# Start-up order of the statistics for elements 2 and 3, the read order of the t/tb products, and the engine that drains the second half of the output

A Trainium2 kernel in raw Bass, reviewed for correctness before it was run.

## The reference

~~~python
import numpy as np
import jax
import jax.numpy as jnp
def _softmax(x, axis=-1):
    return jax.nn.softmax(x, axis=axis)
def _gelu(x):
    return jax.nn.gelu(x, approximate=True)
def _silu(x):
    return jax.nn.silu(x)
def _sigmoid(x):
    return jax.nn.sigmoid(x)
def _layernorm(x, axis=-1, eps=1e-05):
    m = jnp.mean(x, axis=axis, keepdims=True)
    v = jnp.var(x, axis=axis, keepdims=True)
    return (x - m) / jnp.sqrt(v + eps)
def _scatter_add(tgt, idx, src, axis=0):
    return tgt.at[idx].add(src)
def _segment_sum(src, seg, n):
    return jax.ops.segment_sum(src, seg, n)
kernel_name = 'mk_conv_preact_d1_conv_nhwc16_r2_6c1e6b'
def setup_inputs(seed: int=0):
    np.random.seed(seed)
    _w = jnp.asarray
    def _rec_inputs():
        import jax
        import jax.numpy as jnp
        _gk = jax.random.key(seed)
        x = -0.0002928 + 1 * jax.random.normal(jax.random.fold_in(_gk, 1), (8, 256, 32, 16), jnp.float32)
        return x
    x = _rec_inputs()
    def _L0_conv_setup():
        import jax, jax.numpy as jnp
        import numpy as np
        B, S, C_IN, M = (8, 256, 32, 16)
        C_OUT, N_HEADS = (32, 8)
        C_H = C_OUT * N_HEADS
        def _mv_linear(x, W, b):
            return jnp.einsum('oc,bscm->bsom', W, x) + b[None, None, :, None]
        key = jax.random.key(seed)
        ks = jax.random.split(key, 9)
        scale = 0.02
        return {'x': jax.random.normal(ks[0], (B, S, C_IN, M), dtype=jnp.float32), 'Wq': jax.random.normal(ks[1], (C_H, C_IN), dtype=jnp.float32) * scale, 'bq': jnp.zeros((C_H,), dtype=jnp.float32), 'Wk': jax.random.normal(ks[2], (C_H, C_IN), dtype=jnp.float32) * scale, 'bk': jnp.zeros((C_H,), dtype=jnp.float32), 'Wv': jax.random.normal(ks[3], (C_H, C_IN), dtype=jnp.float32) * scale, 'bv': jnp.zeros((C_H,), dtype=jnp.float32), 'Wo': jax.random.normal(ks[4], (C_OUT, C_H), dtype=jnp.float32) * scale, 'bo': jnp.zeros((C_OUT,), dtype=jnp.float32)}
    _L0_conv_all = _L0_conv_setup()
    _L0_conv_in = {k: v for k, v in _L0_conv_all.items() if k in ('Wq', 'bq', 'Wk', 'bk', 'Wv', 'bv', 'Wo', 'bo')}
    del _L0_conv_all
    return {'x': x, 'L0_conv_Wq': _L0_conv_in['Wq'], 'L0_conv_bq': _L0_conv_in['bq'], 'L0_conv_Wk': _L0_conv_in['Wk'], 'L0_conv_bk': _L0_conv_in['bk'], 'L0_conv_Wv': _L0_conv_in['Wv'], 'L0_conv_bv': _L0_conv_in['bv'], 'L0_conv_Wo': _L0_conv_in['Wo'], 'L0_conv_bo': _L0_conv_in['bo']}
def reference(x, L0_conv_Wq, L0_conv_bq, L0_conv_Wk, L0_conv_bk, L0_conv_Wv, L0_conv_bv, L0_conv_Wo, L0_conv_bo):
    import jax
    import jax.numpy as jnp
    def _L0_conv_ref(x, Wq, bq, Wk, bk, Wv, bv, Wo, bo):
        import jax, jax.numpy as jnp
        import numpy as np
        B, S, C_IN, M = (8, 256, 32, 16)
        C_OUT, N_HEADS = (32, 8)
        C_H = C_OUT * N_HEADS
        def _mv_linear(x, W, b):
            return jnp.einsum('oc,bscm->bsom', W, x) + b[None, None, :, None]
        Q = _mv_linear(x, Wq, bq)
        K = _mv_linear(x, Wk, bk)
        V = _mv_linear(x, Wv, bv)
        Vp = jnp.transpose(V, (0, 3, 1, 2))
        Kt = jnp.transpose(K, (0, 3, 1, 2))
        Qp = jnp.transpose(Q, (0, 3, 2, 1))
        QK = Qp @ Kt
        A = jax.nn.softmax(QK, axis=-1)
        out = jnp.einsum('bmcC,bmsC->bsCm', A, Vp)
        return _mv_linear(out, Wo, bo)
    def _gn(v, G=8, eps=1e-05):
        B_, H_, W_, C_ = v.shape
        g = v.reshape(B_, H_, W_, G, C_ // G)
        m = jnp.mean(g, axis=(1, 2, 4), keepdims=True)
        s = jnp.var(g, axis=(1, 2, 4), keepdims=True)
        return ((g - m) / jnp.sqrt(s + eps)).reshape(v.shape)
    def _ln_c(v, eps=1e-06):
        m = jnp.mean(v, axis=-1, keepdims=True)
        s = jnp.var(v, axis=-1, keepdims=True)
        return (v - m) / jnp.sqrt(s + eps)
    def _ln_t(v, eps=1e-05):
        m = jnp.mean(v, axis=-1, keepdims=True)
        s = jnp.var(v, axis=-1, keepdims=True)
        return (v - m) / jnp.sqrt(s + eps)
    def _to_tokens(v):
        B_, H_, W_, C_ = v.shape
        return v.reshape(B_, H_ * W_, C_)
    def _from_tokens(t, like):
        return t.reshape(like.shape)
    x = x + _L0_conv_ref(_gn(x), L0_conv_Wq, L0_conv_bq, L0_conv_Wk, L0_conv_bk, L0_conv_Wv, L0_conv_bv, L0_conv_Wo, L0_conv_bo)
    return x
_drawn_inputs = setup_inputs
def setup_inputs(seed=0):
    import zlib
    import numpy as np
    out = dict(_drawn_inputs(seed))
    spreads = {'L0_conv_bq': (0.0, 0.388),
     'L0_conv_bk': (0.0, 0.338),
     'L0_conv_bv': (0.0, 0.1),
     'L0_conv_bo': (0.0, 0.1)}
    factors = {'L0_conv_Wq': 8.0, 'L0_conv_Wk': 3.111}
    for name, (base, spread) in spreads.items():
        noise = np.random.default_rng([zlib.crc32(name.encode()), seed]).standard_normal(out[name].shape)
        drawn = base * np.exp(spread * noise) if base else spread * noise
        out[name] = jnp.asarray(drawn.astype(out[name].dtype))
    for name, factor in factors.items():
        out[name] = (out[name] * factor).astype(out[name].dtype)
    return out
~~~

## The kernel before

This version passed the check below.

Parts that the change does not touch are left out, as marked.

~~~python
import numpy as np
from contextlib import ExitStack
import concourse.bass as bass
from concourse import mybir
B, S, C, M = 8, 256, 32, 16
CH = 256
G = 8
P = 128
Q = P // C
T = M // Q
SC = S // P
HC = CH // P
PER_GROUP = S * C * (M // G)
EPS = 1e-5
NP = 3
ST = NP * (C + 1)
NS = 4
SLOTS = 16
GROUPS = 4
AHEAD = 3
LEAD = 2
DIAG = 0
PICK = DIAG + C
LOMASK = PICK + M
OWN = LOMASK + 1
NCONST = OWN + Q
XS = 5
PE_AT = dict(sums2=1, rows=1, mean=3, sums3=3, y23=4, a=5, t=7, gram=10, sums0=10, gsums=12, weights=13, sums1=13,
             variance=15, y01=15)
DVE_AT = dict(variance=0, invert3=1, groups=2, mean=4, acc=4, y23=5, invert0=6, a=6, t0=8, tb=9, t1=9, t2=10, t3=11,
              invert1=11, gram=13, weights=14, invert2=13, trace=14)
ACT_AT = dict(y01=0)
def shape_constants():
    p = np.arange(P)
    k = np.zeros((P, NCONST), np.float32)
    k[p, DIAG + p % C] = 1.0
    for m in range(M):
        k[C * (m % Q) + m // Q, PICK + m] = 1.0
    k[1:2 * C:2, LOMASK] = -1.0
    k[NP * C + 1, LOMASK] = -1.0
    k[p, OWN + p // C] = 1.0
    return k
def build(nc, x_rows, x_cols, wq_stack, wk_rep, bk_rep, wv, wo, bv, bo_rep, consts, y_cols):
    f32 = mybir.dt.float32
    f32r = mybir.dt.float32r
    ALU = mybir.AluOpType
    ACT = mybir.ActivationFunctionType
    AX = mybir.AxisListType
    ctx = ExitStack()
    with ctx:
        def sb(name, shape, dt=f32):
            return ctx.enter_context(nc.sbuf_tensor(name, shape, dt))
        def bank(name):
            return ctx.enter_context(nc.psum_tensor(name, [P, 512], f32))
        def sem(name):
            return ctx.enter_context(nc.semaphore(name))
# ... lines 57 to 196 left out
        def ts_of(k):
            return range(0, T) if k < B - 1 else range(0, 2) if k == B - 1 else range(2, T)
        def yb_of(j):
            return 2 if j == B - 1 else j % 2
        block = ctx.enter_context(nc.Block())
        @block.sync
        def _(sp):
# ... lines 204 to 233 left out
            def store(j):
                sp.wait_ge(y01_read, j + 1)
                sp.wait_ge(y23_read, j + 1)
                sp.dma_start(y_cols[j], yb[:, yb_of(j), :, :]).then_inc(y_stored[j % 2], 16)
            load_rows(0)
            load_rows(1)
            sp.wait_ge(mean_done, 1)
            load_rows(2)
            sp.wait_ge(hi_done, 1)
# ... lines 243 to 265 left out
            sp.wait_ge(y01_read, B)
            sp.dma_start(y_cols[B - 1, :, 0:2, :], yb[:, 2, 0:2, :]).then_inc(end_stored, 16)
            sp.wait_ge(y23_read, B)
            sp.dma_start(y_cols[B - 1, :, 3:4, :], yb[:, 2, 3:4, :]).then_inc(end_stored, 16)
            sp.wait_ge(y_stored[0], 16 * 4)
            sp.wait_ge(y_stored[1], 16 * 3)
            sp.wait_ge(end_stored, 48)
        @block.tensor
        def _(pe):
            def keep_warm(n):
                for _ in range(n):
                    nc.tensor.matmul(bz[:, 0:P], idle[:, :], idle[:, :], start=True, stop=True)
            def sum_rows(j):
                pe.wait_ge(xs_loaded[j], 16)
                if j >= 2:
                    pe.wait_ge(vare_done, 1 if j == 2 else j)
                for ch in range(SC):
                    for hf in range(2):
# ... lines 284 to 287 left out
                mm.then_inc(part_mm, 1)
            def mean(j):
                pe.wait_ge(part_done, j + 1)
                for hf in range(2):
                    mm = nc.tensor.matmul(stat_bank(j)[:, 4 * hf:4 * hf + 4], mean_m[:, hf, :], part[:, :],
                                          start=True, stop=True)
                mm.then_inc(mean_mm, 1)
            def gram_of(j):
                pe.wait_ge(mean_done, j + 1)
                pe.wait_ge(centred, j + 1)
                if j == 0:
                    pe.wait_ge(centred_by_dve, 1)
                if j >= 3:
                    pe.wait_ge(t_done, 4 * (j - 1) + 2)
                for t in range(T):
                    for ch in range(SC):
                        for q in range(Q):
                            mm = nc.tensor.matmul(stat_bank(j)[C * q:C * q + C, C * t:C * t + C],
                                                  xc[:, j % 2, ch, Q * t + q, 0:C], xc[:, j % 2, ch, Q * t + q, 0:C],
                                                  start=(ch == 0), stop=(ch == SC - 1))
                mm.then_inc(gram_mm, 1)
            def sums_of(j):
                for q in range(Q):
                    for ch in range(SC):
                        for t in range(T):
                            mm = nc.tensor.matmul(stat_bank(j)[C * t:C * t + C, T * C + q:T * C + q + 1],
                                                  xc[:, j % 2, ch, Q * t + q, 0:C],
                                                  xc[:, j % 2, ch, Q * t + q, C:C + 1],
                                                  start=(ch == 0), stop=(ch == SC - 1))
                mm.then_inc(sums_mm, 1)
            def variance(j):
                pe.wait_ge(gram_done, j + 1)
                pe.wait_ge(trace_done, j + 1)
                if j == 0:
                    pe.wait_ge(set_blocks, 2)
                if j == 2:
                    pe.wait_ge(t_done, 4 + 2)
                for k in range(2):
                    mm = nc.tensor.matmul(stat_bank(j)[:, T * k:T * (k + 1)], half_m[:, k, :], trace[:, :],
                                          start=True, stop=True)
                if j == 0:
                    for k in range(2):
                        for q in range(Q):
                            mm = nc.tensor.matmul(stat_bank(j)[C * q:C * q + C, 8 + k:9 + k],
                                                  half_m[:, k, C * q:C * q + C], trace[:, q:q + 1],
                                                  start=True, stop=True)
                mm.then_inc(var_mm, 1)
            def t_product(j):
                pe.wait_ge(gnorm_done, j + 1)
                if j == 1:
                    pe.wait_ge(gram_done, 3)
                    pe.wait_ge(tb_done, 1)
                elif j >= 2:
                    pe.wait_ge(t_done, 4 * j)
                    after(pe, a_done, j - 2)
                    after(pe, y01_read, j - 3)
                    after(pe, y23_read, j - 3)
                    pe.wait_ge(mean_done, min(j + 2, B))
                    pe.wait_ge(vare_done, j + 1)
                for q in range(Q):
                    mm = nc.tensor.matmul(t_places(j)[q], gnorm[C * q:C * q + C, :, :].rearrange("p t c -> p (t c)"),
                                          wk_sb[C * q:C * q + C, :], start=True, stop=True)
                mm.then_inc(t_mm, 1)
# ... lines 351 to 354 left out
            def score(n):
                b, s = n // SLOTS, n % SLOTS
                tt, h, q = s // 8, s // 4 % 2, s % 4
                if b == 0 and tt == 0:
                    pe.wait_ge(first_stacked[q], 32)
                else:
                    pe.wait_ge(stacked[b % 2][q], 32 * (b // 2 + 1))
                pe.wait_ge(bias_stacked[b % 2], 32 * (b // 2 + 1))
                after(pe, exped, n - NS + 1)
                nc.tensor.matmul(s_bank[q][:, :], wq_st[:, P * h:P * h + P],
                                 stack[:, b % 2, q, 2 * tt:2 * tt + 2, :].rearrange("p t n -> p (t n)"),
                                 start=True, stop=True).then_inc(scores, 1)
            def column_sums(b, g):
                tt, h = g // 2, g % 2
                pe.wait_ge(inverted, GROUPS * b + g + 1)
                if g == 0:
                    after(pe, acc_read, b)
                    if b == 0:
                        pe.wait_ge(vare_done, 2)
                pe.wait_ge(t_done, 4 * min(b + 3, B) - 3)
                opens, closes = (0,), (GROUPS - 1,)
                if b == B - 1:
# ... lines 377 to 379 left out
                for i in range(2):
                    t = 2 * tt + i
                    for q in range(Q):
                        at = 2 * P * t + C * (2 * q + h)
                        mm = nc.tensor.matmul(acc[C * q:C * q + C, 0:CH], recip[:, at:at + C],
                                              e_sb[:, 4 * g + q, i, :],
                                              start=(g in opens and i == 0), stop=(g in closes and i == 1))
                mm.then_inc(summed, 1)
            def a_columns(k):
                pe.wait_ge(acc_read, k + 1)
                if k < B:
                    pe.wait_ge(t_done, 4 * min(k + 3, B) - 1)
                    after(pe, beff_done, k)
                else:
                    pe.wait_ge(t_done, 4 * B - 2)
                ms = slice(Q * ts_of(k)[0], Q * (ts_of(k)[-1] + 1))
                for h in range(HC):
# ... lines 397 to 399 left out
            def weights(k):
# ... lines 401 to 405 left out
                if k < B:
                    pe.wait_ge(t_done, 4 * min(k + 4, B) - 1)
                if k == 0:
                    pe.wait_ge(set_out, 1)
# ... lines 410 to 415 left out
                for h in range(HC):
                    for kind in range(2):
                        for q in range(Q):
                            a_of = aT[:, h, :] if kind == 0 else aR[:, h, 1, :]
                            a_of = a_of.rearrange("p (t q) -> p t q", q=Q)[:, ts[0]:ts[-1] + 1, q]
                            mm = nc.tensor.matmul(dst[C * q:C * q + C, P:P + n], (wobv, wowv)[kind][:, h, :], a_of,
                                                  start=(h == 0 and kind == 0), stop=(h == HC - 1 and kind == 1))
                mm.then_inc(w_mm, 1)
            def y_half(k, ts, dst, done):
                j = element_of(k)
                pe.wait_ge(beff_done, k + 1)
                pe.wait_ge(xT_loaded[j], 16)
                if k < B:
                    pe.wait_ge(t_done, 4 * min(k + 4, B))
                    after(pe, y01_read, k if ts[0] == 0 else k + 1)
                    after(pe, y23_read, min(k, B - 1))
                for i, t in enumerate(ts):
                    for q in range(Q):
                        mm = nc.tensor.matmul(dst[C * q:C * q + C, S * i:S * i + S], wf[C * q:C * q + C, t, :],
                                              xT[C * q:C * q + C, j, t, :], start=True, stop=True)
                mm.then_inc(done, 1)
            def element(b):
                last = b == B - 1
                for s in range(SLOTS):
                    n = SLOTS * b + s
                    if n + AHEAD < SLOTS * B:
                        score(n + AHEAD)
                    if b == 0:
                        if s == 0:
                            t_product(1)
                            tb_product(1)
                        if s == 3:
                            variance(2)
                        if s == 5:
                            sum_rows(3)
                        if s == 7:
                            mean(3)
                        if s == 9:
                            t_product(2)
                            tb_product(2)
                        if s == 11:
                            column_sums(0, 0)
                        if s == 12:
                            gram_of(3)
                        if s == 13:
                            column_sums(0, 1)
                            sums_of(3)
                        if s == 15:
                            variance(3)
                        continue
                    if s == PE_AT["sums2"]:
                        column_sums(b - 1, 2)
                    if b + 3 < B and s == PE_AT["rows"]:
                        sum_rows(b + 3)
                    if b + 3 < B and s == PE_AT["mean"]:
                        mean(b + 3)
                    if s == PE_AT["sums3"]:
                        column_sums(b - 1, 3)
                    if b >= 2 and s == PE_AT["y23"]:
                        y_half(b - 2, (2, 3), bz, y23_mm)
                    if s == PE_AT["a"]:
                        a_columns(b - 1)
                    if b + 2 < B and s == PE_AT["t"]:
                        t_product(b + 2)
                        tb_product(b + 2)
                    if b + 3 < B and s == PE_AT["gram"]:
                        gram_of(b + 3)
                    if s == (6 if last else PE_AT["sums0"]):
                        column_sums(b, 0)
                    if b + 3 < B and s == PE_AT["gsums"]:
                        sums_of(b + 3)
                    if s == (9 if last else PE_AT["sums1"]):
                        column_sums(b, 1)
                    if s == (10 if last else PE_AT["weights"]):
                        weights(b - 1)
                    if b + 3 < B and s == PE_AT["variance"]:
                        variance(b + 3)
                    if s == (11 if last else PE_AT["y01"]):
                        y_half(b - 1, (0, 1), bz, y01_mm)
                    if last and s == 12:
                        a_columns(B - 1)
                        y_half(B - 2, (2, 3), bx, y23_mm)
                    if last and s == 13:
                        column_sums(B - 1, 2)
                    if last and s == 15:
                        weights(B - 1)
            pe.wait_ge(set_idle, 1)
# ... lines 503 to 506 left out
            pe.wait_ge(set_blocks, 1)
            mean(0)
            sum_rows(1)
            keep_warm(3)
            mean(1)
            pe.wait_ge(set_zeros, 1)
            gram_of(0)
            sums_of(0)
            keep_warm(3)
            variance(0)
            keep_warm(2)
            pe.wait_ge(wk_loaded, 16)
            t_product(0)
            tb_product(0)
            gram_of(1)
            sums_of(1)
            sum_rows(2)
            keep_warm(8)
            variance(1)
            mean(2)
            keep_warm(4)
            pe.wait_ge(wq_done, 1)
            pe.wait_ge(t_done, 4)
            score(0)
            score(1)
            gram_of(2)
            sums_of(2)
            score(2)
            for b in range(B):
                element(b)
            column_sums(B - 1, GROUPS - 1)
            y_half(B - 1, (0, 1), bz, y01_mm)
            a_columns(B)
            weights(B)
            y_half(B, (2,), s_bank[0], y01_mm)
            y_half(B, (3,), s_bank[1], y23_mm)
        @block.vector
        def _(dve):
            def sum_groups(j):
# ... lines 546 to 548 left out
            def read_mean(j):
                dve.wait_ge(mean_mm, j + 1)
                nc.vector.tensor_copy(nm[:, j, :], stat_bank(j)[:, 0:G]).then_inc(mean_done, 1)
            def read_gram(j):
                dve.wait_ge(sums_mm, j + 1)
                after(dve, gnorm_done, j)
                after(dve, ssum_done, j)
                nc.vector.tensor_copy(gram[:, :], stat_bank(j)[:, 0:T * C + T]).then_inc(gram_done, 1)
            def sum_diagonal(j):
                dve.wait_ge(diag_done, j + 1)
                nc.vector.tensor_reduce(trace[:, :], gdiag[:, :, :], op=ALU.add, axis=AX.X).then_inc(trace_done, 1)
            def read_variance(j):
                dve.wait_ge(var_mm, j + 1)
                n = 10 if j == 0 else 8
                nc.vector.tensor_scalar(vare[:, j, 0:n], stat_bank(j)[:, 0:n], EPS, None, ALU.add
                                        ).then_inc(vare_done, 1)
# ... lines 565 to 569 left out
                last.then_inc(rs2_done, 1)
            def read_t(j, t):
                dve.wait_ge(t_mm, j + 1)
                dve.wait_ge(ssum_done, j + 1)
                after(dve, lo_done, 2 * j)
                nc.vector.scalar_tensor_tensor(t_sb[:, 1 + t, :], bk_sb[:, :], ssum[:, t:t + 1], t_places(j)[t],
                                               ALU.mult, ALU.add).then_inc(t_done, 1)
            def read_tb(j):
                dve.wait_ge(tb_mm, j + 1)
                after(dve, lo_done, 2 * j)
# ... lines 580 to 586 left out
            def invert(b, g):
                tt, h = g // 2, g % 2
                dve.wait_ge(exped, SLOTS * b + 4 * (g + 1))
                if b == 0 and g == 0:
                    dve.wait_ge(set_recip, 1)
                places = recip[:, :].rearrange("p (t k) -> p t k", t=T)[:, 2 * tt:2 * tt + 2, C * h:2 * P:2 * C]
                nc.vector.reciprocal(places, rowsum[:, g, :, :]).then_inc(inverted, 1)
            def read_acc(k):
                dve.wait_ge(summed, GROUPS * (k + 1) if k < B - 1 else GROUPS * (B - 1) + 2 * (k - B + 2))
                after(dve, a_mm, k)
                nc.vector.tensor_copy(a_sb[:, :], acc[:, 0:CH]).then_inc(acc_read, 1)
            def read_a(k):
                dve.wait_ge(a_mm, k + 1)
# ... lines 600 to 604 left out
            def read_weights(k):
# ... lines 606 to 609 left out
                if k < B:
                    after(dve, y01_read, k)
                    after(dve, y23_read, k)
                nc.vector.tensor_tensor(wf[:, ts[0]:ts[-1] + 1, :], src[:, 0:n * C].rearrange("p (t c) -> p t c", t=n),
                                        diag_m[:, None, :].to_broadcast([P, n, C]), ALU.add).then_inc(wf_done, 1)
                nc.vector.tensor_scalar(beff[:, ts[0]:ts[-1] + 1], src[:, P:P + n], bo_sb[:, 0:1], None, ALU.add
                                        ).then_inc(beff_done, 1)
            def read_y23(k, dst):
                j = element_of(k)
                ts = (2, 3) if k < B else (3,)
                n = len(ts)
                dve.wait_ge(y23_mm, min(k + 1, B))
                if k < B - 1:
                    after(dve, y_stored[j % 2], 16 * (j // 2))
                dve.wait_ge(beff_done, k + 1)
                nc.vector.tensor_tensor(yb[:, yb_of(j), ts[0]:ts[-1] + 1, :],
                                        dst[:, 0:S * n].rearrange("p (i s) -> p i s", i=n),
                                        beff[:, ts[0]:ts[-1] + 1, None].to_broadcast([P, n, S]), ALU.add
                                        ).then_inc(y23_read, 1)
            def element(b):
                last = b == B - 1
                for s in range(SLOTS):
                    n = SLOTS * b + s
                    if n + LEAD < SLOTS * B:
                        maximum(n + LEAD)
                    if b == 0:
                        if s == 0:
                            read_t(1, 0)
                        if s == 1:
                            read_tb(1)
                            read_t(1, 1)
                        if s == 2:
                            read_t(1, 2)
                        if s == 3:
                            read_t(1, 3)
                        if s == 4:
                            read_variance(2)
                        if s == 6:
                            sum_groups(3)
                        if s == 7:
                            read_mean(3)
                        if s == 9:
                            invert(0, 0)
                        if s == 10:
                            read_t(2, 0)
                            read_tb(2)
                        if s == 11:
                            read_t(2, 1)
                        if s == 12:
                            read_t(2, 2)
                            invert(0, 1)
                        if s == 13:
                            read_t(2, 3)
                            read_gram(3)
                        if s == 14:
                            invert(0, 2)
                        if s == 15:
                            sum_diagonal(3)
                        continue
                    if b + 2 < B and s == DVE_AT["variance"]:
                        read_variance(b + 2)
                    if s == DVE_AT["invert3"]:
                        invert(b - 1, 3)
                    if b + 3 < B and s == DVE_AT["groups"]:
                        sum_groups(b + 3)
                    if b + 3 < B and s == DVE_AT["mean"]:
                        read_mean(b + 3)
                    if s == DVE_AT["acc"]:
                        read_acc(b - 1)
                    if b >= 2 and s == DVE_AT["y23"]:
                        read_y23(b - 2, bz)
                    if s == (5 if last else DVE_AT["invert0"]):
                        invert(b, 0)
                    if s == DVE_AT["a"]:
                        read_a(b - 1)
                    if b + 2 < B:
                        if s == DVE_AT["t0"]:
                            read_t(b + 2, 0)
                        if s == DVE_AT["tb"]:
                            read_tb(b + 2)
                        if s == DVE_AT["t1"]:
                            read_t(b + 2, 1)
                        if s == DVE_AT["t2"]:
                            read_t(b + 2, 2)
                        if s == DVE_AT["t3"]:
                            read_t(b + 2, 3)
                    if s == (8 if last else DVE_AT["invert1"]):
                        invert(b, 1)
                    if b + 3 < B and s == DVE_AT["gram"]:
                        read_gram(b + 3)
                    if last and s == 10:
                        read_acc(B - 1)
                    if s == (11 if last else DVE_AT["weights"]):
                        read_weights(b - 1)
                    if s == (12 if last else DVE_AT["invert2"]):
                        invert(b, 2)
                    if last and s == 13:
                        read_a(B - 1)
                        read_y23(B - 2, bx)
                    if b + 3 < B and s == DVE_AT["trace"]:
                        sum_diagonal(b + 3)
            def centre(j, chunks, done):
                dve.wait_ge(mean_done, j + 1)
                after(dve, sums_mm, j - 1)
                shift = nm[:, j, :, None, None].to_broadcast([P, G, M // G, C])
# ... lines 715 to 718 left out
                last.then_inc(done, 1)
            def diagonal_first(j):
                dve.wait_ge(k_loaded, 16)
                dve.wait_ge(sums_mm, j + 1)
# ... lines 723 to 726 left out
            def gnorm_first():
                dve.wait_ge(rs2_done, 1)
                dve.wait_ge(gram_done, 1)
                nc.vector.tensor_tensor(gnorm[:, :, :], gram[:, 0:T * C].rearrange("p (t c) -> p t c", t=T),
                                        rs2[:, :, None].to_broadcast([P, T, C]),
                                        ALU.mult).then_inc(gnorm_done, 1)
            def low_first(first, count, high, low):
                rows = slice(first, first + count)
                dve.wait_ge(high, 1 if first < 3 else 2)
                nc.vector.tensor_tensor(t_parts[:, 0, 1, rows, :], t_sb[:, rows, :], t_parts[:, 0, 0, rows, :].bitcast(f32),
                                        ALU.subtract).then_inc(low, 1)
            nc.vector.memset(ones[:, :], 1.0).then_inc(set_ones, 1)
# ... lines 739 to 750 left out
            read_mean(1)
            diagonal_first(0)
            sum_diagonal(0)
            read_gram(0)
            read_variance(0)
            gnorm_first()
            dve.wait_ge(bk_loaded, 16)
            dve.wait_ge(set_zeros, 1)
            read_t(0, 0)
            read_t(0, 1)
            read_tb(0)
            low_first(1, 2, hi_done, lo_done)
            low_first(0, 1, bias_hi_done, bias_lo_done)
            dve.wait_ge(wq_hi_done, 1)
            nc.vector.scalar_tensor_tensor(wq_st[:, :], wq_hi[:, :].bitcast(f32), k_sb[0:ST, LOMASK:LOMASK + 1],
                                           wq_raw[:, :], ALU.mult, ALU.add).then_inc(wq_done, 1)
            read_gram(1)
            read_t(0, 2)
            read_t(0, 3)
            dve.wait_ge(t_done, 4)
            nc.vector.tensor_copy(t_parts[:, 0, 0, 3:5, :], t_sb[:, 3:5, :]).then_inc(hi_done, 1)
            low_first(3, 2, hi_done, lo_done)
            sum_diagonal(1)
            sum_groups(2)
            read_variance(1)
            read_mean(2)
            maximum(0)
            dve.wait_ge(centred, 2)
            dve.wait_ge(xs_loaded[2], 16)
            centre(2, (0, 1), centred)
            maximum(1)
            diagonal_first(2)
            read_gram(2)
            sum_diagonal(2)
            dve.wait_ge(w_loaded, 16 * 4)
            nc.vector.tensor_reduce(wv_sum[:, :], wv_sb[:, :, :], op=ALU.add, axis=AX.X).then_inc(wv_sum_done, 1)
            for b in range(B):
                element(b)
            def scale_wo_last(k):
                ms = slice(Q * ts_of(k)[0], Q * (ts_of(k)[-1] + 1))
                n = ms.stop - ms.start
                dve.wait_ge(a_done, k + 1)
                dve.wait_ge(woR_done, 1)
                nc.vector.tensor_tensor(ws[:, :, ms, :], woR[:, :, :, :],
                                        aT[:, :, ms, None].to_broadcast([P, HC, n, C]), ALU.mult
                                        ).then_inc(ws_done, 1)
# ... lines 797 to 804 left out
            read_weights(B)
            read_y23(B, s_bank[1])
        @block.scalar
        def _(act):
            def exponentials(n):
                b, s = n // SLOTS, n % SLOTS
                g, q = s // 4, s % 4
                act.wait_ge(maxed, n + 1)
                if q == 0:
                    after(act, summed, GROUPS * (b - 1) + g + 1)
                for i in range(2):
                    last = nc.scalar.activation(e_sb[:, s, i, :], s_bank[q][:, CH * i:CH * i + CH], ACT.Exp,
                                                bias=negmax[:, q, i:i + 1], accum_out=rowsum[:, g, i, q:q + 1])
                last.then_inc(exped, 1)
            def read_y01(k):
                j = element_of(k)
                ts, src = ((0, 1), bz) if k < B else ((2,), s_bank[0])
                act.wait_ge(y01_mm, k + 1)
                act.wait_ge(beff_done, k + 1)
                if k < B - 1:
                    after(act, y_stored[j % 2], 16 * (j // 2))
                for i, t in enumerate(ts):
                    last = nc.scalar.activation(yb[:, yb_of(j), t, :], src[:, S * i:S * i + S], ACT.Identity,
                                                bias=beff[:, t:t + 1])
                last.then_inc(y01_read, 1)
            act.dma_start(k_sb[:, :], consts).then_inc(k_loaded, 16)
            nc.scalar.preload_act_table(ACT.Exp)
            act.wait_ge(xs_loaded[0], 16)
            act.dma_start(wk_sb[:, :], wk_rep).then_inc(wk_loaded, 16)
            act.dma_start(wq_raw[:, :], wq_stack).then_inc(wq_loaded, 16)
            act.dma_start(bk_sb[:, :], bk_rep).then_inc(bk_loaded, 16)
            for dst, src in ((bv_sb, bv), (bo_sb, bo_rep)):
                act.dma_start(dst[:, :], src).then_inc(w_loaded, 16)
            for dst, src in ((wo_sb, wo), (wv_sb, wv)):
                act.dma_start(dst[:, :, :], src.rearrange("(h p) c -> p h c", p=P)).then_inc(w_loaded, 16)
            act.wait_ge(wq_loaded, 16)
            nc.scalar.activation(wq_hi[:, :], wq_raw[:, :], ACT.Copy).then_inc(wq_hi_done, 1)
            def high_first(first, count, done):
                rows = slice(first, first + count)
                nc.scalar.activation(t_parts[:, 0, 0, rows, :], t_sb[:, rows, :], ACT.Copy).then_inc(done, 1)
            act.wait_ge(t_done, 2)
            high_first(1, 2, hi_done)
            act.wait_ge(tb_done, 1)
            high_first(0, 1, bias_hi_done)
            act.wait_ge(lo_done, 1)
            for q in range(Q):
                act.dma_start(stack[2 * C:3 * C, 0, q, 0:2, :].bitcast(f32),
                              t_parts[C * q:C * q + C, 0, 1, 1:3, :].bitcast(f32)).then_inc(first_stacked[q], 16)
                if q == 0:
                    act.wait_ge(bias_lo_done, 1)
                    act.dma_start(stack[NP * C + 2:ST, 0].bitcast(f32), t_parts[0:M, 0, 1, 0, :].bitcast(f32)
                                  ).then_inc(bias_stacked[0], 16)
            for b in range(B):
                for s in range(SLOTS):
                    exponentials(SLOTS * b + s)
                    if b >= 2 and s == ACT_AT["y01"]:
                        read_y01(b - 2)
                    if b == B - 1 and s == 12:
                        read_y01(B - 2)
            read_y01(B - 1)
            read_y01(B)
            act.wait_ge(y01_read, B + 1)
            act.dma_start(y_cols[B - 1, :, 2:3, :], yb[:, 2, 2:3, :]).then_inc(end_stored, 16)
        @block.gpsimd
        def _(pool):
            def centre_rows(j, chunks=range(SC)):
                pool.wait_ge(mean_done, j + 1)
                pool.wait_ge(xs_loaded[j], 16)
                after(pool, sums_mm, j - 1)
                for ch in chunks:
# ... lines 875 to 879 left out
            def diagonal(j):
                pool.wait_ge(gram_done, j + 1)
                after(pool, trace_done, j)
                nc.gpsimd.tensor_tensor(gdiag[:, :, :], gram[:, 0:T * C].rearrange("p (t c) -> p t c", t=T),
                                        diag_m[:, None, :].to_broadcast([P, T, C]), ALU.mult
                                        ).then_inc(diag_done, 1)
            def normalise(j):
                pool.wait_ge(rs2_done, j + 1)
                pool.wait_ge(gram_done, j + 1)
                after(pool, t_mm, j)
                nc.gpsimd.tensor_tensor(gnorm[:, :, :], gram[:, 0:T * C].rearrange("p (t c) -> p t c", t=T),
# ... lines 891 to 895 left out
            def deviations(j):
                if j == 0:
                    pool.wait_ge(vare_done, 1)
                    nc.gpsimd.tensor_tensor(rs[:, :], vare[:, 0, 8:10], power[:, 0:2], ALU.pow).then_inc(rs_done, 1)
                    pool.wait_ge(rs_done, 1)
                    pool.wait_ge(gram_done, 1)
                    nc.gpsimd.tensor_tensor(ssum[:, :].rearrange("p (k i) -> p k i", k=2),
                                            gram[:, T * C:T * C + T].rearrange("p (k i) -> p k i", k=2),
                                            rs[:, :, None].to_broadcast([P, 2, 2]), ALU.mult).then_inc(ssum_done, 1)
                else:
                    inverse_all(j)
                    pool.wait_ge(rs_all_done, j + 1)
                    pool.wait_ge(gram_done, j + 1)
                    after(pool, sblk_done, j)
                    after(pool, t_done, 4 * j)
                    for q in range(Q):
                        rows = slice(C * q, C * q + C)
# ... lines 913 to 928 left out
            def parts(j, first, count):
                rows = slice(first, first + count)
                pool.wait_ge(t_done, 4 * j + (2 if first == 0 else 4))
                if first == 0:
                    pool.wait_ge(tb_done, j + 1)
# ... lines 934 to 937 left out
                    if j == 2:
                        for q in range(Q):
                            pool.wait_ge(first_stacked[q], 32)
                nc.gpsimd.tensor_copy(t_parts[:, j % 2, 0, rows, :], t_sb[:, rows, :]).then_inc(hi_done, 1)
                pool.wait_ge(hi_done, 2 * j + (1 if first == 0 else 2))
                nc.gpsimd.tensor_tensor(t_parts[:, j % 2, 1, rows, :], t_sb[:, rows, :],
                                        t_parts[:, j % 2, 0, rows, :].bitcast(f32), ALU.subtract).then_inc(lo_done, 1)
            def scale_wo(k):
                j = element_of(k)
# ... lines 947 to 1007 left out
def kernel(x, L0_conv_Wq, L0_conv_bq, L0_conv_Wk, L0_conv_bk, L0_conv_Wv, L0_conv_bv, L0_conv_Wo, L0_conv_bo):
# ... lines 1009 to 1012 left out
    arrays = {
# ... lines 1014 to 1021 left out
        "bo_rep": np.tile(bo, Q)[:, None],
# ... lines 1023 to 1026 left out
    args = [nc.dram_tensor(name, a.shape, mybir.dt.from_np(a.dtype), kind="ExternalInput").ap()
            for name, a in arrays.items()]
    y = nc.dram_tensor("y_cols", (B, P, T, S), mybir.dt.float32, kind="ExternalOutput").ap()
# ... lines 1030 to 1033 left out
~~~

## The change

The change shortens the path to the first scores of element 1. It issues `t_product(1)` at once and moves the gram and sums of element 2 behind it and the variance of element 2 from slot 3 to slot 5, with element 3's steps shifted by one or two slots. In steady state VectorE reads `t1` before `tb`, so that the next gram can start sooner, and `column_sums(b, 0)` is issued ahead of that gram. The `y23` evacuation moves from VectorE to ScalarE for elements 0 to 5, to relieve VectorE.

~~~diff
--- before.py
+++ after.py
@@ -26,11 +26,11 @@
 NCONST = OWN + Q
 XS = 5
 PE_AT = dict(sums2=1, rows=1, mean=3, sums3=3, y23=4, a=5, t=7, gram=10, sums0=10, gsums=12, weights=13, sums1=13,
              variance=15, y01=15)
-DVE_AT = dict(variance=0, invert3=1, groups=2, mean=4, acc=4, y23=5, invert0=6, a=6, t0=8, tb=9, t1=9, t2=10, t3=11,
+DVE_AT = dict(variance=0, invert3=1, groups=2, mean=4, acc=4, invert0=6, a=6, t0=8, t1=8, tb=9, t2=10, t3=11,
               invert1=11, gram=13, weights=14, invert2=13, trace=14)
-ACT_AT = dict(y01=0)
+ACT_AT = dict(y01=0, y23=4)
 def shape_constants():
     p = np.arange(P)
     k = np.zeros((P, NCONST), np.float32)
     k[p, DIAG + p % C] = 1.0
@@ -296,9 +296,9 @@
                 pe.wait_ge(mean_done, j + 1)
                 pe.wait_ge(centred, j + 1)
                 if j == 0:
                     pe.wait_ge(centred_by_dve, 1)
-                if j >= 3:
+                if j >= 2:
                     pe.wait_ge(t_done, 4 * (j - 1) + 2)
                 for t in range(T):
                     for ch in range(SC):
                         for q in range(Q):
@@ -319,10 +319,8 @@
                 pe.wait_ge(gram_done, j + 1)
                 pe.wait_ge(trace_done, j + 1)
                 if j == 0:
                     pe.wait_ge(set_blocks, 2)
-                if j == 2:
-                    pe.wait_ge(t_done, 4 + 2)
                 for k in range(2):
                     mm = nc.tensor.matmul(stat_bank(j)[:, T * k:T * (k + 1)], half_m[:, k, :], trace[:, :],
                                           start=True, stop=True)
                 if j == 0:
@@ -334,9 +332,9 @@
                 mm.then_inc(var_mm, 1)
             def t_product(j):
                 pe.wait_ge(gnorm_done, j + 1)
                 if j == 1:
-                    pe.wait_ge(gram_done, 3)
+                    pe.wait_ge(mean_done, 3)
                     pe.wait_ge(tb_done, 1)
                 elif j >= 2:
                     pe.wait_ge(t_done, 4 * j)
                     after(pe, a_done, j - 2)
@@ -443,32 +441,37 @@
                     if b == 0:
                         if s == 0:
                             t_product(1)
                             tb_product(1)
+                        if s == 2:
+                            gram_of(2)
                         if s == 3:
+                            sums_of(2)
+                        if s == 5:
                             variance(2)
-                        if s == 5:
+                        if s == 7:
                             sum_rows(3)
-                        if s == 7:
+                        if s == 8:
                             mean(3)
-                        if s == 9:
+                        if s == 10:
                             t_product(2)
                             tb_product(2)
-                        if s == 11:
+                        if s == 12:
                             column_sums(0, 0)
-                        if s == 12:
+                        if s == 13:
                             gram_of(3)
-                        if s == 13:
+                        if s == 14:
                             column_sums(0, 1)
                             sums_of(3)
-                        if s == 15:
-                            variance(3)
                         continue
+                    late = 1 if b == 1 else 0
+                    if b == 1 and s == 1:
+                        variance(3)
                     if s == PE_AT["sums2"]:
                         column_sums(b - 1, 2)
-                    if b + 3 < B and s == PE_AT["rows"]:
+                    if b + 3 < B and s == PE_AT["rows"] + late:
                         sum_rows(b + 3)
-                    if b + 3 < B and s == PE_AT["mean"]:
+                    if b + 3 < B and s == PE_AT["mean"] + late:
                         mean(b + 3)
                     if s == PE_AT["sums3"]:
                         column_sums(b - 1, 3)
                     if b >= 2 and s == PE_AT["y23"]:
@@ -477,12 +480,12 @@
                         a_columns(b - 1)
                     if b + 2 < B and s == PE_AT["t"]:
                         t_product(b + 2)
                         tb_product(b + 2)
+                    if s == (6 if last else PE_AT["sums0"]):
+                        column_sums(b, 0)
                     if b + 3 < B and s == PE_AT["gram"]:
                         gram_of(b + 3)
-                    if s == (6 if last else PE_AT["sums0"]):
-                        column_sums(b, 0)
                     if b + 3 < B and s == PE_AT["gsums"]:
                         sums_of(b + 3)
                     if s == (9 if last else PE_AT["sums1"]):
                         column_sums(b, 1)
@@ -528,10 +531,8 @@
             pe.wait_ge(wq_done, 1)
             pe.wait_ge(t_done, 4)
             score(0)
             score(1)
-            gram_of(2)
-            sums_of(2)
             score(2)
             for b in range(B):
                 element(b)
             column_sums(B - 1, GROUPS - 1)
@@ -635,61 +636,63 @@
                     if b == 0:
                         if s == 0:
                             read_t(1, 0)
                         if s == 1:
+                            read_t(1, 1)
                             read_tb(1)
-                            read_t(1, 1)
                         if s == 2:
                             read_t(1, 2)
                         if s == 3:
                             read_t(1, 3)
+                            diagonal_first(2)
                         if s == 4:
+                            read_gram(2)
+                            sum_diagonal(2)
+                        if s == 6:
                             read_variance(2)
-                        if s == 6:
+                        if s == 7:
                             sum_groups(3)
-                        if s == 7:
+                        if s == 9:
                             read_mean(3)
-                        if s == 9:
                             invert(0, 0)
-                        if s == 10:
+                        if s == 11:
                             read_t(2, 0)
-                            read_tb(2)
-                        if s == 11:
                             read_t(2, 1)
                         if s == 12:
-                            read_t(2, 2)
+                            read_tb(2)
                             invert(0, 1)
                         if s == 13:
+                            read_t(2, 2)
+                        if s == 14:
                             read_t(2, 3)
-                            read_gram(3)
-                        if s == 14:
                             invert(0, 2)
                         if s == 15:
-                            sum_diagonal(3)
+                            read_gram(3)
                         continue
-                    if b + 2 < B and s == DVE_AT["variance"]:
+                    late = 1 if b == 1 else 0
+                    if b == 1 and s == 0:
+                        sum_diagonal(3)
+                    if b + 2 < B and s == DVE_AT["variance"] + late:
                         read_variance(b + 2)
                     if s == DVE_AT["invert3"]:
                         invert(b - 1, 3)
-                    if b + 3 < B and s == DVE_AT["groups"]:
+                    if b + 3 < B and s == DVE_AT["groups"] + late:
                         sum_groups(b + 3)
-                    if b + 3 < B and s == DVE_AT["mean"]:
+                    if b + 3 < B and s == DVE_AT["mean"] + late:
                         read_mean(b + 3)
                     if s == DVE_AT["acc"]:
                         read_acc(b - 1)
-                    if b >= 2 and s == DVE_AT["y23"]:
-                        read_y23(b - 2, bz)
                     if s == (5 if last else DVE_AT["invert0"]):
                         invert(b, 0)
                     if s == DVE_AT["a"]:
                         read_a(b - 1)
                     if b + 2 < B:
                         if s == DVE_AT["t0"]:
                             read_t(b + 2, 0)
+                        if s == DVE_AT["t1"]:
+                            read_t(b + 2, 1)
                         if s == DVE_AT["tb"]:
                             read_tb(b + 2)
-                        if s == DVE_AT["t1"]:
-                            read_t(b + 2, 1)
                         if s == DVE_AT["t2"]:
                             read_t(b + 2, 2)
                         if s == DVE_AT["t3"]:
                             read_t(b + 2, 3)
@@ -778,11 +781,8 @@
             dve.wait_ge(centred, 2)
             dve.wait_ge(xs_loaded[2], 16)
             centre(2, (0, 1), centred)
             maximum(1)
-            diagonal_first(2)
-            read_gram(2)
-            sum_diagonal(2)
             dve.wait_ge(w_loaded, 16 * 4)
             nc.vector.tensor_reduce(wv_sum[:, :], wv_sb[:, :, :], op=ALU.add, axis=AX.X).then_inc(wv_sum_done, 1)
             for b in range(B):
                 element(b)
@@ -826,8 +826,16 @@
                 for i, t in enumerate(ts):
                     last = nc.scalar.activation(yb[:, yb_of(j), t, :], src[:, S * i:S * i + S], ACT.Identity,
                                                 bias=beff[:, t:t + 1])
                 last.then_inc(y01_read, 1)
+            def read_y23(k):
+                act.wait_ge(y23_mm, k + 1)
+                act.wait_ge(beff_done, k + 1)
+                after(act, y_stored[k % 2], 16 * (k // 2))
+                for i in range(2):
+                    last = nc.scalar.activation(yb[:, yb_of(k), 2 + i, :], bz[:, S * i:S * i + S], ACT.Identity,
+                                                bias=beff[:, 2 + i:3 + i])
+                last.then_inc(y23_read, 1)
             act.dma_start(k_sb[:, :], consts).then_inc(k_loaded, 16)
             nc.scalar.preload_act_table(ACT.Exp)
             act.wait_ge(xs_loaded[0], 16)
             act.dma_start(wk_sb[:, :], wk_rep).then_inc(wk_loaded, 16)
@@ -858,8 +866,10 @@
                 for s in range(SLOTS):
                     exponentials(SLOTS * b + s)
                     if b >= 2 and s == ACT_AT["y01"]:
                         read_y01(b - 2)
+                    if b >= 2 and s == ACT_AT["y23"]:
+                        read_y23(b - 2)
                     if b == B - 1 and s == 12:
                         read_y01(B - 2)
             read_y01(B - 1)
             read_y01(B)
~~~

## The check

The check is the build for the chip, then a run in the instruction-level simulator with its race detector on. The run must end, and the outputs must be finite and agree with the reference within bounds. The ways it can end:

A. it passes
B. a data race: two accesses to the same memory (SBUF, PSUM or DRAM) that nothing orders, a PSUM bank conflict among them
C. a semaphore race: a wait that different increments can meet, or an increment or clear that is not ordered with a wait and can change what the wait sees
D. deadlock or hang: instructions wait on each other for ever, whether the build finds the cycle, the simulator stops, or the run times out
E. NaN or inf turns up in an output or on the way
F. wrong values: finite, but they differ from the reference by more than the check allows
G. a read of memory that was never written or still holds another tile's data, or an access out of bounds
H. the build refuses the kernel: no space, an operand or instruction that the hardware rules do not allow, or a check of the builder such as low-precision accumulation
I. the chip stops the program with an error

## The review, before the run

The definitions of the banks, `t_places`, `tb_product` and most of the SP and Pool programs are not shown. Bank sharing is inferred from the waits: `t_places(j)` for j ≥ 1 appears to be acc, the stat bank, the a/weights bank and `bz`, in that order.

**Stat bank, element 2.** `t_product(1)` now overwrites it before `gram_of(2)`.
- Its last reader before that is `read_mean(2)`, covered by `pe.wait_ge(mean_done, 3)`. `read_variance(1)` precedes `read_mean(2)` on VectorE, so acc (`stat_bank(1)`) is free too.
- `gram_of(2)` then needs `read_t(1, 1)` done. With `if j >= 2`, it waits for t_done 4·1+2 = 6, which is `read_t(1,0)` and `read_t(1,1)`.
- `variance(2)` follows on the same queue behind gram_done 3 and trace_done 3, so its removed wait on 6 is redundant.
- `sum_rows(3)` still waits for vare_done 3. `t_product(2)` still waits for mean_done 4.

**tb after t1 (least trusted).** Formerly t_done 4(j-1)+2 also implied `read_tb(j-1)`; now it does not.
- If tb shared the stat bank, `gram_of` and `read_t(j, 1)` would both collide with it.
- The old code argues against that. After `tb_product(0)` PE runs `gram_of(1)`, `sum_rows(2)` and `keep_warm(8)` with no wait on tb_done, so tb(0) is not in acc, the stat bank or `bz`.
- `t_product(1)` waits for tb_done 1, which points at the a/weights bank. `read_tb` still precedes `read_t(j, 2)`, and `a_columns` and `weights` wait for the third t read.
- `parts(j, 0, ...)` on Pool waits for t_done and tb_done separately.

**Deadlock, b = 0.**
- PE slot 2 (`gram_of(2)`) needs VectorE slot 1, which needs score(3) from PE slot 0.
- VectorE slot 3 (`diagonal_first(2)`) needs sums_mm 3 from PE slot 3. Score(6) there needs exped 3, hence maximum(2) from VectorE slot 0.
- PE slot 5 (`variance(2)`) needs VectorE slot 4. VectorE slot 6 reads it. PE slot 7 needs vare_done 3.
- PE slot 8 needs part_done 4 from VectorE slot 7. PE slot 10 needs mean_done 4 from VectorE slot 9.
- PE slot 12 needs t_done 9, and slot 13 needs t_done 10, both from VectorE slot 11.
- VectorE slot 15 needs sums_mm 4 from PE slot 14.
- In b = 1, trace(3) at VectorE slot 0 feeds PE slot 1, VectorE slot 1, then `sum_rows(4)` at PE slot 2. `sum_groups(4)` at VectorE slot 3 feeds `mean(4)` at PE slot 4, which is read at VectorE slot 5. No cycle.

**Shared SBUF.** `sum_diagonal(3)` rewrites `trace` after `read_variance(2)`. `sum_groups(3)` and `sum_groups(4)` rewrite `part` after the preceding `read_mean`. `diagonal_first(2)` rewrites `gdiag` after `sum_diagonal(1)`, and Pool's next write waits for trace_done 3. xc parity is still guarded by sums_mm.

**ScalarE `read_y23`.**
- `y_half(b-2, (2,3))` is at PE slot 4. Score(16b+7) before it needs only exped 16b+4, which ScalarE posts before its wait.
- The next writers of `bz` are covered: `t_product(b+2)` waits for y23_read j-3 = b-1, and `y_half(b-1, (0,1))` waits for y23_read b-1.
- `beff` reuse is covered by `after(dve, y23_read, k)` in `read_weights`.
- yb reuse is covered by `y_stored[k % 2]` at 16·(k//2), the same count `read_y01` uses.

**y23_read from two engines.** ScalarE makes increments 1 to 6 and VectorE makes 7 and 8. `y_half(6, (2,3))` waits for y23_read 6, and VectorE waits for the resulting y23_mm 7, so the increments are ordered. The total of 8 matches SP's final wait.

**`column_sums(b, 0)` ahead of gram.** Different banks. It keeps its own waits on inverted, acc_read and t_done 4(b+2)+1. No `start=True` enters acc while its group is open, because `t_product` precedes it.

**Build and numerics.** `DVE_AT["y23"]` has no visible user left. `late` is set after the b = 0 `continue`. Shapes match the VectorE form, and Identity with a [P,1] bias is already used by `read_y01`. The arithmetic is unchanged.

Chances: A 86%, B 6%, C 2%, D 3%, E 0.5%, F 1%, G 0.5%, H 0.5%, I 0.5%.

Forecast: A

## The result

The version passed the check. It also gave the right result on a Trainium2 chip.

## Which parts matter

Each of these was run through the same check:

- the change without its part at lines 323 to 470 (from `if j == 2:`) of the kernel before: deadlocked ("DeadlockException: Deadlock detected! / simulate(): machine quiescent with 18 timeline(s) still parked — deadlock: /   core 0 I-2349: parked on SemWait { wait: SyncWait { sync_type: semaphore, id: 150, ant_name: Some("t_mm"), wait_mode: sem_ge_imm, wait_value: Some(2), wait_reg: None }, receive_overhead_ns: 11 }")
- the change without its part at lines 782 to 862 (from `diagonal_first(2)`) of the kernel before: deadlocked ("DeadlockException: Deadlock detected! / simulate(): machine quiescent with 57 timeline(s) still parked — deadlock: /   core 0 I-2411: parked on SemWait { wait: SyncWait { sync_type: semaphore, id: 137, ant_name: Some("sums_mm"), wait_mode: sem_ge_imm, wait_value: Some(3), wait_reg: None }, receive_overhead_ns: 11 }")

## Why

**`t_product(1)` ahead of `gram_of(2)`.** The wait changed from `pe.wait_ge(gram_done, 3)` to `pe.wait_ge(mean_done, 3)`. In code order PE now has `t_product(1)` in slot 0 of element 0, `gram_of(2)` in slot 2 and `sums_of(2)` in slot 3. VectorE has `read_t(1, 0)` in slot 0 and `read_gram(2)` in slot 4. `mean_done` reaches 3 in VectorE's prelude through `read_mean(2)`, so nothing later has to run first.

The first ablation restores the old lines 323 to 470 and deadlocks. PE again has `t_product(1)` behind `gram_done` 3, and `gram_of(2)` and `sums_of(2)` now stand in neither the prelude nor element 0. VectorE's `read_t(1, 0)` comes before `read_gram(2)`, the third increment of `gram_done`. So VectorE waits for `t_product(1)`, and PE waits for a `read_gram(2)` that VectorE cannot reach. The reported wait, `t_mm` at 2, fits the one in `read_t(1, 0)`. Keeping only the `gram_done` line, with the new schedule, was not run. By code order it gives the same cycle.

**Moving element 2's reads with its matmuls.** The second ablation puts `diagonal_first(2)`, `read_gram(2)` and `sum_diagonal(2)` back in VectorE's prelude, and also removes ScalarE's `read_y23`. `diagonal_first(2)` then stands before VectorE's element 0 and waits for `sums_mm` 3. PE gives that in slot 3, behind `gram_of(2)` in slot 2, which waits for `t_done` 6. The fifth and sixth `t_done` increments are `read_t(1, 0)` and `read_t(1, 1)`, behind the parked VectorE. The reported wait on `sums_mm` at 3 fits this. The two engines' halves of the move must therefore go together.

**Stat bank reuse.** `gram_of` now has `if j >= 2:` with `t_done` 4·1+2 = 6 for element 2. `read_t(1, 1)` was moved before `read_tb(1)`, and six means the first two reads of element 1 are done. `variance(2)` lost its wait on 6 but sits behind `gram_of(2)` on the same queue and waits for `gram_done` and `trace_done` at 3. Leaving `j >= 3` would have let PE write the bank while element 1's products could still be unread, if they share it as the waits suggest. Not run.

**`tb` read after `t1`.** The value 4(j-1)+2 no longer implies that `read_tb(j-1)` is done. By the waits printed, this is safe only if `tb` lies outside the stat bank. Its source lines are left out. The pass under the race detector supports it, but no run isolates it.

**`y23` on ScalarE.** ScalarE issues `exponentials(16b+4)` before `read_y23(b-2)`. On PE, `score(16b+7)` comes before the matching `y_half` in slot 4 and waits on ScalarE for no more than `exped` 16b+4, so this hand-over closes no cycle. Reuse of `bz` is held by `after(pe, y23_read, j - 3)` in `t_product`. `y_half` also carries waits on `y01_read` and `y23_read`.

**Two engines on `y23_read`.** ScalarE gives increments 1 to 6, for k = 0 to 5. VectorE gives 7 and 8, for k = 6 and B. `y_half(6, (2, 3), bx)` waits for `y23_read` 6 before it posts `y23_mm` 7, and VectorE waits for that 7. The same `y_half` also waits for `y01_read` 7, which comes from `read_y01(6)`, behind `read_y23(5)` in ScalarE's program order. No run removes either wait.

**Not settled.** No run tests the `y23` move, the `j >= 2` line, or `column_sums(b, 0)` ahead of the gram on its own.

## On a chip

A simulator pass does not by itself show that real engine timing keeps two engines off one PSUM bank and quadrant. The Trainium skill's PSUM page says the hardware does not arbitrate such a collision but raises an error and can return wrong data. Here the result on a Trainium2 chip was also right, which supports the ordering for the timings that run had.

## The review in hindsight

The forecast of A was right. The deciding step was the slot-by-slot walk under "Deadlock, b = 0", above all "PE slot 2 (`gram_of(2)`) needs VectorE slot 1" and "VectorE slot 3 (`diagonal_first(2)`) needs sums_mm 3 from PE slot 3". Both ablations end in a deadlock between PE and VectorE around element 2's gram and its reads, so the walk looked in the right place.

One argument was thinner than it was written. From PE's work after `tb_product(0)` the review concluded "so tb(0) is not in acc, the stat bank or `bz`", then relied on that for later elements. `t_places(j)` takes the element, and the place of tb, which is not shown, may too, so a place used for element 0 need not hold for element 1 onwards. The added hint from `tb_done` in `t_product(1)` is only suggestive. The review did name this as the place of least trust.

The treatment of `y23_read` was complete: it counted six increments from ScalarE and two from VectorE, and named the `y23_mm` 7 hand-over that orders them.

## What to carry to other kernels

When a producer step moves later on one in-order queue, list every wait, on any engine, that depends on it, and move the reader and the guarding wait together. Both ablations here kept only part of the move, and both deadlocked. When reads on one queue are reordered, restate what each waited value now implies. When increments of one semaphore pass to a second engine, find the chain that orders the last increment of the first before the first of the second.
